# Splitting the ragged last row tile out of the TensorE software-pipeline loop in the binary-layer phase of a four-layer GNN kernel

A Trainium2 kernel in raw Bass, reviewed for correctness before it was run.

## The reference

~~~python
import numpy as np
import jax
import jax.numpy as jnp
def _softmax(x, axis=-1):
    return jax.nn.softmax(x, axis=axis)
def _gelu(x):
    return jax.nn.gelu(x, approximate=True)
def _silu(x):
    return jax.nn.silu(x)
def _sigmoid(x):
    return jax.nn.sigmoid(x)
def _layernorm(x, axis=-1, eps=1e-05):
    m = jnp.mean(x, axis=axis, keepdims=True)
    v = jnp.var(x, axis=axis, keepdims=True)
    return (x - m) / jnp.sqrt(v + eps)
def _scatter_add(tgt, idx, src, axis=0):
    return tgt.at[idx].add(src)
def _segment_sum(src, seg, n):
    return jax.ops.segment_sum(src, seg, n)
kernel_name = 'mk_adj_resnorm_d4_adj_r2_ca4e2f'
def setup_inputs(seed: int=0):
    np.random.seed(seed)
    _w = jnp.asarray
    def _rec_inputs():
        import jax
        import jax.numpy as jnp
        _gk = jax.random.key(seed)
        x = -0.0002928 + 1 * jax.random.normal(jax.random.fold_in(_gk, 1), (1354, 256), jnp.float32)
        _w = (1.0 + jnp.arange(1354, dtype=jnp.float32)) ** (-0.5)
        _w = _w / _w.mean()
        _pij = jnp.clip(0.0118168 * _w[:, None] * _w[None, :], 0.0, 1.0)
        _a = jax.random.uniform(jax.random.fold_in(_gk, 2), (1354, 1354)) < _pij
        _a = jnp.logical_or(_a, jnp.eye(1354, dtype=bool))
        _af = _a.astype(jnp.float32)
        _af = _af * jax.random.uniform(jax.random.fold_in(_gk, 3), (1354, 1354), jnp.float32, 0.05, 1)
        adj = _af
        return (x, adj)
    x, adj = _rec_inputs()
    def _L0_gnn_setup():
        import jax, jax.numpy as jnp
        import numpy as np
        def _bin_sign(v):
            return jnp.sign(v)
        def _bin_sign_z(v):
            return jnp.maximum(jnp.sign(v), 0.0)
        key = jax.random.key(seed)
        k1, k2, k3 = jax.random.split(key, 3)
        N, D_IN, D_OUT = (4096, 256, 256)
        x = jax.random.normal(k1, (N, D_IN), dtype=jnp.float32)
        support = jax.random.uniform(k2, (N, N), dtype=jnp.float32)
        weight = jax.random.normal(k3, (D_OUT, D_IN), dtype=jnp.float32)
        return {'x': x, 'support': support, 'weight': weight}
    _L0_gnn_all = _L0_gnn_setup()
    _L0_gnn_in = {k: v for k, v in _L0_gnn_all.items() if k in ('weight',)}
    del _L0_gnn_all
    def _L1_gnn_setup():
        import jax, jax.numpy as jnp
        import numpy as np
        N = 3072
        D_IN = 256
        D_OUT = 256
        DENSITY = 0.005
        key = jax.random.key(seed)
        ks = jax.random.split(key, 12)
        x = jax.random.normal(ks[0], (N, D_IN), dtype=jnp.float32)
        adj_a = (jax.random.uniform(ks[1], (N, N)) < DENSITY).astype(jnp.float32)
        adj_b = (jax.random.uniform(ks[2], (N, N)) < DENSITY).astype(jnp.float32)
        W_sa = jax.random.normal(ks[3], (D_IN, D_OUT), dtype=jnp.float32) * (1.414 / np.sqrt(D_IN + D_OUT))
        a_sa = jax.random.normal(ks[4], (1, 2 * D_OUT), dtype=jnp.float32) * (1.414 / np.sqrt(1 + 2 * D_OUT))
        stdv = 1.0 / np.sqrt(D_OUT)
        W_gcnb = jax.random.uniform(ks[5], (D_IN, D_OUT), minval=-stdv, maxval=stdv, dtype=jnp.float32)
        b_gcnb = jax.random.uniform(ks[6], (D_OUT,), minval=-stdv, maxval=stdv, dtype=jnp.float32)
        s = 1.0 / np.sqrt(2 * D_IN)
        Wa = jax.random.uniform(ks[7], (1, 2 * D_IN), minval=-s, maxval=s, dtype=jnp.float32)
        ba = jax.random.uniform(ks[8], (1,), minval=-s, maxval=s, dtype=jnp.float32)
        Wb = jax.random.uniform(ks[9], (1, 2 * D_IN), minval=-s, maxval=s, dtype=jnp.float32)
        bb = jax.random.uniform(ks[10], (1,), minval=-s, maxval=s, dtype=jnp.float32)
        return {'x': x, 'adj_a': adj_a, 'adj_b': adj_b, 'W_sa': W_sa, 'a_sa': a_sa, 'W_gcnb': W_gcnb, 'b_gcnb': b_gcnb, 'Wa': Wa, 'ba': ba, 'Wb': Wb, 'bb': bb}
    _L1_gnn_all = _L1_gnn_setup()
    _L1_gnn_in = {k: v for k, v in _L1_gnn_all.items() if k in ('W_sa', 'a_sa', 'W_gcnb', 'b_gcnb', 'Wa', 'ba', 'Wb', 'bb')}
    del _L1_gnn_all
    def _L2_gnn_setup():
        import jax, jax.numpy as jnp
        import numpy as np
        N = 4096
        F_IN = 256
        F_OUT = 256
        DENSITY = 0.01
        key = jax.random.key(seed)
        k_x, k_adj, k_w, k_b = jax.random.split(key, 4)
        input_features = jax.random.normal(k_x, (N, F_IN), dtype=jnp.float32)
        adj = (jax.random.uniform(k_adj, (N, N)) < DENSITY).astype(jnp.float32)
        idx = jnp.arange(N)
        adj = adj.at[idx, idx].set(1.0)
        W = jax.random.normal(k_w, (F_IN, F_OUT), dtype=jnp.float32) / np.sqrt(F_IN)
        b = jax.random.normal(k_b, (F_OUT,), dtype=jnp.float32) * 0.01
        return {'input_features': input_features, 'adj': adj, 'W': W, 'b': b}
    _L2_gnn_all = _L2_gnn_setup()
    _L2_gnn_in = {k: v for k, v in _L2_gnn_all.items() if k in ('W', 'b')}
    del _L2_gnn_all
    def _L3_gnn_setup():
        import jax, jax.numpy as jnp
        import numpy as np
        N = 4096
        D = 256
        L = 2
        NEG_SLOPE = 0.01
        def _gat_layer(x, W, adj):
            proj = x @ W
            Wh, Ws = jnp.split(proj, 2, axis=-1)
            scores = Wh @ Ws.T
            a = jax.nn.softmax(scores, axis=-1) * adj
            out = a @ Wh
            out = out + x
            return jax.nn.leaky_relu(out, NEG_SLOPE)
        key = jax.random.key(seed)
        k1, k2, k3 = jax.random.split(key, 3)
        inputs = jax.random.normal(k1, (N, D), dtype=jnp.float32)
        adj = jax.random.randint(k2, (N, N), 0, 2).astype(jnp.float32)
        W_stack = jax.random.normal(k3, (L, D, 2 * D), dtype=jnp.float32) * (1.0 / np.sqrt(D))
        return {'inputs': inputs, 'adj': adj, 'W_stack': W_stack}
    _L3_gnn_all = _L3_gnn_setup()
    _L3_gnn_in = {k: v for k, v in _L3_gnn_all.items() if k in ('W_stack',)}
    del _L3_gnn_all
    return {'x': x, 'adj': adj, 'L0_gnn_weight': _L0_gnn_in['weight'], 'L1_gnn_W_sa': _L1_gnn_in['W_sa'], 'L1_gnn_a_sa': _L1_gnn_in['a_sa'], 'L1_gnn_W_gcnb': _L1_gnn_in['W_gcnb'], 'L1_gnn_b_gcnb': _L1_gnn_in['b_gcnb'], 'L1_gnn_Wa': _L1_gnn_in['Wa'], 'L1_gnn_ba': _L1_gnn_in['ba'], 'L1_gnn_Wb': _L1_gnn_in['Wb'], 'L1_gnn_bb': _L1_gnn_in['bb'], 'L2_gnn_W': _L2_gnn_in['W'], 'L2_gnn_b': _L2_gnn_in['b'], 'L3_gnn_W_stack': _L3_gnn_in['W_stack']}
def reference(x, adj, L0_gnn_weight, L1_gnn_W_sa, L1_gnn_a_sa, L1_gnn_W_gcnb, L1_gnn_b_gcnb, L1_gnn_Wa, L1_gnn_ba, L1_gnn_Wb, L1_gnn_bb, L2_gnn_W, L2_gnn_b, L3_gnn_W_stack):
    import jax
    import jax.numpy as jnp
    def _L0_gnn_ref(x, support, weight):
        import jax, jax.numpy as jnp
        import numpy as np
        def _bin_sign(v):
            return jnp.sign(v)
        def _bin_sign_z(v):
            return jnp.maximum(jnp.sign(v), 0.0)
        bw = _bin_sign(weight)
        ba = _bin_sign_z(x)
        xw = ba @ bw.T
        out = support @ xw
        return jax.nn.relu(out)
    def _L1_gnn_ref(x, adj_a, adj_b, W_sa, a_sa, W_gcnb, b_gcnb, Wa, ba, Wb, bb):
        import jax, jax.numpy as jnp
        import numpy as np
        N = 3072
        D_IN = 256
        D_OUT = 256
        DENSITY = 0.005
        type_sum_a = adj_a @ x
        type_sum_b = adj_b @ x
        attn_a = jax.nn.sigmoid(jnp.concatenate([type_sum_a, x], axis=1) @ Wa.T + ba)
        attn_b = jax.nn.sigmoid(jnp.concatenate([type_sum_b, x], axis=1) @ Wb.T + bb)
        h = x @ W_sa
        Hd = h.shape[1]
        s_left = h @ a_sa[0, :Hd]
        s_right = h @ a_sa[0, Hd:]
        scores = s_left[:, None] + s_right[None, :]
        e = jnp.where(adj_a != 0, jnp.exp(-jax.nn.leaky_relu(scores, 0.01)), 0.0)
        attn = e / (jnp.sum(e, axis=1, keepdims=True) + 1e-05)
        x_a = attn @ h
        x_b = adj_b @ (x @ W_gcnb) + b_gcnb
        return jax.nn.sigmoid(attn_a * x_a + attn_b * x_b)
    def _L2_gnn_ref(input_features, adj, W, b):
        import jax, jax.numpy as jnp
        import numpy as np
        N = 4096
        F_IN = 256
        F_OUT = 256
        DENSITY = 0.01
        A = (adj != 0).astype(input_features.dtype)
        hidden = input_features @ W + b
        deg = jnp.sum(A, axis=0)
        return A @ hidden / deg[:, None]
    def _L3_gnn_ref(inputs, adj, W_stack):
        import jax, jax.numpy as jnp
        import numpy as np
        N = 4096
        D = 256
        L = 2
        NEG_SLOPE = 0.01
        def _gat_layer(x, W, adj):
            proj = x @ W
            Wh, Ws = jnp.split(proj, 2, axis=-1)
            scores = Wh @ Ws.T
            a = jax.nn.softmax(scores, axis=-1) * adj
            out = a @ Wh
            out = out + x
            return jax.nn.leaky_relu(out, NEG_SLOPE)
        x = inputs
        for l in range(W_stack.shape[0]):
            x = _gat_layer(x, W_stack[l], adj)
        return x
    x = _layernorm(x + _L0_gnn_ref(x, adj, L0_gnn_weight), axis=-1)
    x = _layernorm(x + _L1_gnn_ref(x, adj, adj, L1_gnn_W_sa, L1_gnn_a_sa, L1_gnn_W_gcnb, L1_gnn_b_gcnb, L1_gnn_Wa, L1_gnn_ba, L1_gnn_Wb, L1_gnn_bb), axis=-1)
    x = _layernorm(x + _L2_gnn_ref(x, adj, L2_gnn_W, L2_gnn_b), axis=-1)
    x = _layernorm(x + _L3_gnn_ref(x, adj, L3_gnn_W_stack), axis=-1)
    return x
_drawn_inputs = setup_inputs
def setup_inputs(seed=0):
    import zlib
    import numpy as np
    out = dict(_drawn_inputs(seed))
    spreads = {}
    factors = {'L1_gnn_a_sa': 8.0, 'L1_gnn_b_gcnb': 8.0, 'L2_gnn_b': 8.0, 'L3_gnn_W_stack': 2.689}
    for name, (base, spread) in spreads.items():
        noise = np.random.default_rng([zlib.crc32(name.encode()), seed]).standard_normal(out[name].shape)
        drawn = base * np.exp(spread * noise) if base else spread * noise
        out[name] = jnp.asarray(drawn.astype(out[name].dtype))
    for name, factor in factors.items():
        out[name] = (out[name] * factor).astype(out[name].dtype)
    return out
~~~

## The kernel before

This version deadlocked:

~~~text
DeadlockException: Deadlock detected!
simulate(): machine quiescent with 6 timeline(s) still parked — deadlock:
  core 0 I-1150: parked on SemWait { wait: SyncWait { sync_type: semaphore, id: 179, ant_name: Some("adjT_banks_read"), wait_mode: sem_ge_reg, wait_value: None, wait_reg: Some("DVE_tmp_1147") }, receive_overhead_ns: 11 }
  core 0 I-184: parked on SemWait { wait: SyncWait { sync_type: semaphore, id: 126, ant_name: Some("binary_var_ready"), wait_mode: sem_ge_reg, wait_value: None, wait_reg: Some("Pool_tmp_181") }, receive_overhead_ns: 35 }
  core 0 I-3186: parked on SemWait { wait: SyncWait { sync_type: semaphore, id: 172, ant_name: Some("gat2_xs_ready"), wait_mode: sem_ge_reg, wait_value: None, wait_reg: Some("SP_tmp_119") }, receive_overhead_ns: 0 }
  core 0 I-3190: parked on DeviceAcquire { device: Engine { engine: Pool, component: WAIT_STAGE }, role: OTHER, parts: DeviceParts { mask: 65535, mode: 0 } }
  core 0 I-3214: parked on SemWait { wait: SyncWait { sync_type: semaphore, id: 178, ant_name: Some("adjT_turned"), wait_mode: sem_ge_reg, wait_value: None, wait_reg: Some("Activation_tmp_575") }, receive_overhead_ns: 4 }
  core 0 I-3289: parked on SemWait { wait: SyncWait { sync_type: semaphore, id: 101, ant_name: Some("adj_in_even"), wait_mode: sem_ge_reg, wait_value: None, wait_reg: Some("PE_tmp_2272") }, receive_overhead_ns: 12 }
  The program has branches, so an instruction said to be still to come may never run.
[cut]
~~~

Parts that the change does not touch are left out, as marked.

~~~python
from contextlib import ExitStack
import concourse.bass as bass
from concourse import mybir
F32 = mybir.dt.float32
F32R = mybir.dt.float32r
BF16 = mybir.dt.bfloat16
ALU = mybir.AluOpType
ACT = mybir.ActivationFunctionType
AX = mybir.AxisListType
P = 128
BANK = 512
LN_EPS = 1e-5
ATTN_EPS = 1e-5
SLOPE = 0.01
MASKED = -3.0e38
class Count:
    def __init__(self, sem, credit=0):
        self.sem, self.credit = sem, credit
    def done(self, n):
        return n + self.credit
    def room(self, i):
        return i + 1
class Chain:
    def __init__(self, eng, sem, steps, i):
        self.eng, self.sem, self.base, self.steps, self.n = eng, sem, i * steps, steps, 0
    def link(self, ins):
        self.n += 1
        assert self.n <= self.steps
        ins.then_inc(self.sem, 1)
        self.eng.wait_ge(self.sem, self.base + self.n)
def pipeline(eng, tiles, stages):
    deep = max(lag for _, lag in stages)
    def step(s, parity, lo, hi):
        for stage, lag in stages:
            if lo - lag >= 0 and hi - lag < tiles:
                stage(s - lag, (parity - lag) % 2)
    first = deep + (tiles - deep) % 2
    for s in range(first):
        step(s, s % 2, s, s)
    with eng.Fori(0, (tiles - first) // 2) as turn:
        for d in range(2):
            step(turn * 2 + (first + d), (first + d) % 2, first, tiles - 1)
    for s in range(tiles, tiles + deep):
        step(s, s % 2, s, s)
def gnn_stack(nc, x, adj, w0, w_sa, a_sa, w_gcn, b_gcn, wa, ba, wb, bb, w2, b2, w3, out):
    N, D = x.shape
    T = -(-N // P)
    FULL = N // P
    TAIL = N - FULL * P
    NP = T * P
    KD = D // P
    assert D == 2 * P and T - FULL == 1 and w3.shape[0] == 2
    CH = [(c, min(c + BANK, N)) for c in range(0, N, BANK)]
    EB = BANK // P
    def kk(k):
        return P if k < FULL else TAIL
    ctx = ExitStack()
    with ctx:
        ctx.enter_context(nc.allow_non_contiguous_dma(reason="weight vectors as columns"))
        def sb(name, shape, dt=F32):
            return ctx.enter_context(nc.sbuf_tensor(name, shape, dt))
        def sem(name, credit=0):
            s = Count(ctx.enter_context(nc.semaphore(name)), credit)
            counts.append(s)
            return s
        counts = []
        adjT = sb("adjT", [P, T, NP])
        x_all = sb("x_all", [P, T, D])
        feats = sb("feats", [P, T, 2, D + 2])
        xs = sb("xs", [P, 2, D])
        xTs = sb("xTs", [P, 2, KD, P])
        vbuf = sb("vbuf", [P, 2, D])
        proj_s = sb("proj_s", [P, 2, 2 * D])
        WhTs = sb("WhTs", [P, 2, KD, P])
        ident = sb("ident", [P, P])
        identb = sb("identb", [P, P], BF16)
        W1 = sb("W1", [P, KD, 2 * D])
        Wcol = sb("Wcol", [P, KD, 6])
        nwl = sb("nwl", [P, KD])
        WLb = sb("WLb", [P, KD, P])
        W2 = sb("W2", [P, KD, D])
        W3 = sb("W3", [P, 2, KD, 2 * D])
        b1b = sb("b1b", [P, D])
        b2b = sb("b2b", [P, D])
        babb = sb("babb", [P, 2])
        hbab = sb("hbab", [P, 2])
        hattn = sb("hattn", [P, T, 2])
        nsr = sb("nsr", [P, T, 1])
        nsl = sb("nsl", [P, NP])
        deg = sb("deg", [P, T])
        rdeg = sb("rdeg", [P, T])
        padone = sb("padone", [P, 1])
        nhalf = sb("nhalf", [P, 1])
        stats = sb("stats", [P, 2, 6])
        mv = sb("mv", [P, 2, 2])
        veps = sb("veps", [P, 2, 1])
        rstd = sb("rstd", [P, 2, 1])
        att_in = sb("att_in", [P, 2, 2])
        att_t = sb("att_t", [P, 2, 2])
        att = sb("att", [P, 2, 2])
        den = sb("den", [P, 2, 1])
        rden = sb("rden", [P, 2, 1])
        idle = sb("idle", [P, 1])
        negmax = sb("negmax", [P, 2, 1])
        esum = sb("esum", [P, 2, 1])
        SLOT = T * D * 4
        arena = sb("arena", [P, 7 * T * D])
        base = nc.sbuf_base - 7 * SLOT
        def at(name, slot, shape, dt=F32, skip=0):
            return nc.alloc_sbuf_tensor_at(name, shape, dt, offset=base + slot * SLOT + skip)
        adj_rows = at("adj_rows", 0, [P, 2, NP])
        xw = at("xw", 1, [P, T, D], F32R)
        hi = at("hi", 2, [P, 2, T, P], F32R)
        lo = at("lo", 3, [P, 2, T, P], F32R)
        adjTs = at("adjTs", 0, [P, 2, T, P])
        escore = at("escore", 1, [P, 2, T, P])
        eT = at("eT", 3, [P, 2, T, P])
        hid = at("hid", 4, [P, T, 2 * D], F32R)
        maskT = at("maskT", 2, [P, 2, T, P], F32R)
        probs = at("probs", 2, [P, 2, NP])
        probsT = at("probsT", 3, [P, 2, T, P])
        WT = [at("WT0", 0, [P, 2 * KD, NP]), at("WT1", 4, [P, 2 * KD, NP])]
        x1 = at("x1", 6, [P, T, D])
        w0n = at("w0n", 4, [P, KD, D])
        w0neg = at("w0neg", 5, [P, KD, D], BF16)
        KB = 2 * KD * D
        w0s = at("w0s", 6, [P, KD, D], BF16)
        w0T = at("w0T", 6, [P, KD, D], BF16, KB)
        pos = at("pos", 6, [P, 2, D], BF16, 2 * KB)
        posT = at("posT", 6, [P, 2, KD, P], BF16, 3 * KB)
        a_b = at("a_b", 6, [P, 2 * D], F32, 4 * KB)
        junk = sb("junk", [P, D])
        psum = ctx.enter_context(nc.psum_tensor("psum", [P, 8, BANK], F32))
        Wh = [feats[:, :, 0, 0:D], feats[:, :, 1, 0:D]]
        def bank(b, lo_=0, hi_=BANK):
            return psum[:, b, lo_:hi_]
        def bankb(b):
            return psum[:, b, :].bitcast(BF16)
        adj_in_tail = sem("adj_in_tail")
        adj_in = [sem("adj_in_even"), sem("adj_in_odd")]
        x_in, w0_in, w_in, a_in, col_in = sem("x_in"), sem("w0_in"), sem("w_in"), sem("a_in"), sem("col_in")
        pads_zero = sem("pads_zero")
        out_done = [sem("out_done_even", 16), sem("out_done_odd", 16)]
        dve_setup, consts_ready = sem("dve_setup"), sem("consts_ready")
        ident_ready, w0_signed, w0T_ps, w0T_ready = sem("ident_ready"), sem("w0_signed"), sem("w0T_ps"), sem("w0T_ready")
        cols_ready = sem("cols_ready")
        pos_ready, pos_ps, posT_ready, xw_ps, xw_ready = (
            sem("pos_ready"), sem("pos_ps", 2), sem("posT_ready", 2), sem("xw_ps", 2), sem("xw_ready", 2))
        class Phase:
            def __init__(s, n):
                s.agg_done = sem(n + "_agg_done", 2)
                s.acc_read = sem(n + "_acc_read", 2)
                s.fin_chain = sem(n + "_fin_chain")
                s.var_ready = sem(n + "_var_ready")
                s.rstd_ready = sem(n + "_rstd_ready")
                s.xs_ready = sem(n + "_xs_ready")
                s.x_stored = sem(n + "_x_stored", 2)
                s.xs_turned = sem(n + "_xs_turned", 2)
                s.xT_ready = sem(n + "_xT_ready", 1)
                s.proj_done = sem(n + "_proj_done", 2)
                s.proj_ready = sem(n + "_proj_ready", 1)
        A, B, C, D1, D2 = (Phase(n) for n in ("binary", "attn", "mean", "gat1", "gat2"))
        BANKS_T = -(-T // EB)
        adjT_turned = sem("adjT_turned", 2 * BANKS_T)
        adjT_banks_read = sem("adjT_banks_read", BANKS_T)
        hi_ready, lo_ready = sem("hi_ready"), sem("lo_ready")
        bprep_adj, bprep_mask, bprep_score, bprep_exp = (
            sem("stationary_adj_ready"), sem("mask_ready"), sem("score_ready"), sem("exp_ready"))
        aggz_done, score_chain, pool_chain = sem("aggz_done", 2), sem("score_chain"), sem("pool_chain")
        att_in_ready, att_ready, gate_in_ready, gate_ready = (
            sem("att_in_ready"), sem("att_ready"), sem("gate_in_ready"), sem("gate_ready"))
        deg_ready = sem("deg_ready")
        hid_chain = sem("hid_chain")
        mask_ready = sem("mean_mask_ready")
        class Gat:
            def __init__(s, n):
                s.WhTs_ready = sem(n + "_WhTs_ready")
                s.scores_done = sem(n + "_scores_done", 2)
                s.max_ready = sem(n + "_max_ready", 1)
                s.probs_ready = sem(n + "_probs_ready", 1)
                s.turned = sem(n + "_turned", 2)
                s.probsT_ready = sem(n + "_probsT_ready", 1)
        G = [Gat("g1"), Gat("g2")]
        class Turn:
            def __init__(s, n):
                s.proj_s_ready = sem(n + "_proj_s_ready", 1)
                s.turned = sem(n + "_WT_turned", 2)
                s.WT_ready = sem(n + "_WT_ready", 1)
        TC, TD = Turn("mean"), Turn("gat1")
        block = ctx.enter_context(nc.Block())
        def credits(eng, *cs):
            for c in cs:
                eng.sem_inc(c.sem, c.credit)
        @block.sync
        def _(sp):
            sp.dma_start(x_all[:, 0:FULL, :], x[0:FULL * P, :].rearrange("(t p) d -> p t d", p=P)).then_inc(x_in.sem, 16)
            sp.dma_start(w0n[:, :, :], w0.rearrange("(k p) d -> p k d", p=P)).then_inc(w0_in.sem, 16)
            def load_rows(i, p):
                sp.wait_ge(adjT_turned.sem, (i + 1) * BANKS_T)
                sp.dma_start(adj_rows[:, p, 0:N], adj[i * P:(i + 1) * P, :] if isinstance(i, int) else
                             adj[bass.ds(i * P, P), :]).then_inc(adj_in[p].sem, 16)
            sp.wait_ge(pads_zero.sem, 1)
            with sp.Fori(0, FULL // 2) as pair:
                load_rows(pair * 2, 0)
                load_rows(pair * 2 + 1, 1)
# ... lines 206 to 208 left out
            def store(i, p):
                sp.wait_ge(D2.xs_ready.sem, D2.xs_ready.done(i + 1))
                sp.dma_start(out[bass.ds(i * P, P), :], xs[:, p, :]).then_inc(out_done[p].sem, 16)
            with sp.Fori(0, FULL // 2) as pair:
                store(pair * 2, 0)
                store(pair * 2 + 1, 1)
# ... lines 215 to 219 left out
        def _(pool):
# ... lines 221 to 234 left out
            def store_x(ph, dst):
# ... lines 236 to 238 left out
                return stage
            pipeline(pool, T, [(rsqrt(A), 1), (store_x(A, x_all), 1)])
            def prep(i, p):
                if isinstance(i, int) and i == 0:
# ... lines 243 to 248 left out
                nc.gpsimd.tensor_scalar(escore[:, p, :, :], adjTs[:, p, :, :], 0.0, MASKED, ALU.is_equal,
                                        ALU.mult).then_inc(bprep_mask.sem, 1)
            pipeline(pool, T, [(prep, 0), (rsqrt(B), 1), (store_x(B, x_all), 1)])
            pipeline(pool, T, [(rsqrt(C), 1), (store_x(C, x_all), 1)])
            def stage_WhT(g, t, wt, done):
                def stage(i, p):
# ... lines 255 to 258 left out
                return stage
            pipeline(pool, T, [(stage_WhT(G[0], TC, WT[0], None), 0), (store_x(D1, x1), 2)])
            pipeline(pool, T, [(stage_WhT(G[1], TD, WT[1], None), 0), (rsqrt(D2), 2)])
        @block.scalar
        def _(act):
# ... lines 264 to 287 left out
            def pos_evac(i, p):
                act.wait_ge(pos_ps.sem, pos_ps.done(i + 1))
                act.wait_ge(xw_ps.sem, xw_ps.room(i))
                nc.scalar.activation(posT[:, p, :, :], bankb(5 + p)[:, 0:D].rearrange("p (k n) -> p k n", k=KD),
                                     ACT.Copy).then_inc(posT_ready.sem, 1)
            pipeline(act, T, [(pos_evac, 0)])
            def xT_evac(ph, b):
                def stage(i, p):
# ... lines 296 to 300 left out
            def adj_evac(i, p):
                act.wait_ge(A.agg_done.sem, A.agg_done.room(i))
                for g in range(BANKS_T):
# ... lines 304 to 308 left out
                    last.then_inc(adjT_banks_read.sem, 1)
            pipeline(act, T, [(xT_evac(A, 5), 3), (adj_evac, 0)])
            def exp_scores(i, p):
                act.wait_ge(bprep_score.sem, i + 1)
                act.wait_ge(B.agg_done.sem, B.agg_done.room(i))
                nc.scalar.activation(eT[:, p, :, :], escore[:, p, :, :], ACT.Exp).then_inc(bprep_exp.sem, 1)
            def gates(i, p):
# ... lines 316 to 318 left out
                nc.scalar.activation(vbuf[:, p, :], vbuf[:, p, :], ACT.Tanh, scale=0.5).then_inc(gate_ready.sem, 1)
            pipeline(act, T, [(xT_evac(B, 5), 3), (exp_scores, 0), (gates, 1)])
            def proj_evac(ph, t, wh):
                def stage(i, p):
# ... lines 323 to 327 left out
            def WT_evac(t, wt, b):
# ... lines 329 to 332 left out
                return stage
            pipeline(act, T, [(WT_evac(TC, WT[0], 6), 4), (xT_evac(C, 5), 3), (proj_evac(C, TC, Wh[0]), 3)])
            def exp_row(g):
                def stage(i, p):
# ... lines 337 to 340 left out
                return stage
            pipeline(act, T, [(xT_evac(D1, 7), 3), (exp_row(G[0]), 0), (proj_evac(D1, TD, Wh[1]), 3), (WT_evac(TD, WT[1], 7), 3)])
            pipeline(act, T, [(exp_row(G[1]), 0)])
        @block.vector
        def _(dve):
# ... lines 346 to 366 left out
            def xw_evac(i, p):
                dve.wait_ge(xw_ps.sem, xw_ps.done(i + 1))
                nc.vector.tensor_copy(xw[:, bass.ds(i, 1), :], bank(3 + p, 0, D).unsqueeze(1)).then_inc(xw_ready.sem, 1)
            pipeline(dve, T, [(positive, 0), (xw_evac, 1)])
            dve.wait_ge(a_in.sem, 16)
            dve.wait_ge(w_in.sem, 16 * 9)
# ... lines 373 to 410 left out
            def evac_a(i, p):
# ... lines 412 to 418 left out
                nc.vector.tensor_copy(nsl[:, bass.ds(i * P, P)], bank(6, P, 2 * P)).then_inc(A.proj_ready.sem, 1)
            pipeline(dve, T, [(lower_bits, 0), (evac_a, 3), (finish_a, 1)])
            def scores_b(i, p):
                c = Chain(dve, score_chain.sem, 1, i)
# ... lines 423 to 434 left out
                nc.vector.scalar_tensor_tensor(out=att_in[:, p:p + 1, :], in0=bank(p, D, D + 2).unsqueeze(1), scalar=0.5,
                                               in1=hattn[:, bass.ds(i, 1), :], op0=ALU.mult, op1=ALU.add).then_inc(att_in_ready.sem, 1)
                c.link(nc.vector.tensor_tensor(vbuf[:, p, :], bank(p, 0, D), b1b[:, :], ALU.add))
                dve.wait_ge(att_ready.sem, i + 1)
                c.link(nc.vector.tensor_scalar(att[:, p, :], att_t[:, p, :], 0.5, 0.5, ALU.mult, ALU.add))
                c.link(nc.vector.tensor_scalar(vbuf[:, p, :], vbuf[:, p, :], att[:, p, 1:2], None, ALU.mult))
                dve.wait_ge(B.agg_done.sem, B.agg_done.done(i + 1))
                c.link(nc.vector.tensor_scalar(den[:, p, :], bank(2 + p, D, D + 1), ATTN_EPS, None, ALU.add))
                c.link(nc.vector.reciprocal(rden[:, p, :], den[:, p, :]))
                c.link(nc.vector.tensor_tensor(rden[:, p, :], rden[:, p, :], att[:, p, 0:1], ALU.mult))
                nc.vector.scalar_tensor_tensor(out=vbuf[:, p, :], in0=bank(2 + p, 0, D), scalar=rden[:, p, :], in1=vbuf[:, p, :],
                                               op0=ALU.mult, op1=ALU.add).then_inc(gate_in_ready.sem, 1)
                dve.wait_ge(gate_ready.sem, i + 1)
                c.link(nc.vector.tensor_scalar(vbuf[:, p, :], vbuf[:, p, :], 0.5, 0.5, ALU.mult, ALU.add))
                c.link(nc.vector.tensor_tensor(vbuf[:, p:p + 1, :], vbuf[:, p:p + 1, :], x_all[:, bass.ds(i, 1), :], ALU.add))
                norm(B, i, p, c, xs_free(B))
            def evac_b(i, p):
                c = Chain(dve, hid_chain.sem, 2, i)
                dve.wait_ge(B.proj_done.sem, B.proj_done.done(i + 1))
                ins = nc.vector.tensor_tensor(junk[:, :], bank(7, 0, D), b2b[:, :], ALU.add)
                ins.then_inc(B.proj_ready.sem, 1)
                dve.wait_ge(B.proj_ready.sem, B.proj_ready.done(i + 1))
                c.link(nc.vector.tensor_copy(hid[:, bass.ds(i, 1), 0:D], junk[:, :].unsqueeze(1)))
                c.link(nc.vector.tensor_tensor(hid[:, bass.ds(i, 1), D:2 * D], junk[:, :].unsqueeze(1),
                                               hid[:, bass.ds(i, 1), 0:D].bitcast(F32), ALU.subtract))
            pipeline(dve, T, [(scores_b, 0), (evac_b, 3), (finish_b, 1)])
            for k in range(T):
                nc.vector.tensor_scalar(probs[:, 0, 0:N], adjT[:, k, 0:N], 0.0, 0.0, ALU.not_equal, ALU.add,
                                        accum_out=deg[:, k:k + 1]).then_inc(deg_ready.sem, 1)
                dve.wait_ge(deg_ready.sem, k + 1)
            nc.vector.tensor_tensor(deg[:, FULL:T], deg[:, FULL:T], padone[:, :], ALU.add).then_inc(deg_ready.sem, 1)
            dve.wait_ge(deg_ready.sem, T + 1)
            nc.vector.reciprocal(rdeg[:, :], deg[:, :]).then_inc(deg_ready.sem, 1)
            dve.wait_ge(deg_ready.sem, T + 2)
            def mask(i, p):
                dve.wait_ge(C.agg_done.sem, C.agg_done.room(i))
                nc.vector.tensor_scalar(maskT[:, p, :, :], adjT[:, :, bass.ds(i * P, P)], 0.0, None,
                                        ALU.not_equal).then_inc(mask_ready.sem, 1)
            def finish_c(i, p):
                c = Chain(dve, C.fin_chain.sem, 4, i)
                dve.wait_ge(C.agg_done.sem, C.agg_done.done(i + 1))
                r = rdeg[:, bass.ds(i, 1)]
                c.link(nc.vector.scalar_tensor_tensor(out=vbuf[:, p:p + 1, :], in0=bank(3 + p, 0, D).unsqueeze(1), scalar=r,
                                                      in1=x_all[:, bass.ds(i, 1), :], op0=ALU.mult, op1=ALU.add))
                c.link(nc.vector.scalar_tensor_tensor(out=vbuf[:, p, :], in0=bank(3 + p, D, 2 * D), scalar=r, in1=vbuf[:, p, :],
                                                      op0=ALU.mult, op1=ALU.add))
                norm(C, i, p, c, xs_free(C))
            pipeline(dve, T, [(mask, 0), (finish_c, 1)])
            nc.vector.memset(probs[:, :, N:NP], 0.0).then_inc(pads_zero.sem, 1)
            def turn_evac(g):
                def stage(i, p):
                    dve.wait_ge(g.turned.sem, g.turned.done(i + 1))
                    nc.vector.tensor_tensor(probsT[:, p, :, :], psum[:, 3:3 + BANKS_T, :].rearrange("p b (k n) -> p (b k) n", n=P)[:, 0:T, :],
                                            adjT[:, :, bass.ds(i * P, P)], ALU.mult).then_inc(g.probsT_ready.sem, 1)
                return stage
            def row_max(g):
                def stage(i, p):
                    dve.wait_ge(g.scores_done.sem, g.scores_done.done(i + 1))
                    nc.vector.tensor_reduce(negmax[:, p, :], psum[:, 0:len(CH), :].rearrange("p b n -> p (b n)")[:, 0:N], AX.X,
                                            ALU.max, negate=True).then_inc(g.max_ready.sem, 1)
                return stage
            def gat_out(ph, c, i, p, xin):
                dve.wait_ge(ph.agg_done.sem, ph.agg_done.done(i + 1))
                c.link(nc.vector.reciprocal(rden[:, p, :], esum[:, p, :]))
                ins = nc.vector.scalar_tensor_tensor(out=vbuf[:, p:p + 1, :], in0=bank(6, 0, D).unsqueeze(1), scalar=rden[:, p, :],
                                                     in1=xin[:, bass.ds(i, 1), :], op0=ALU.mult, op1=ALU.add)
                ins.then_inc(ph.acc_read.sem, 1)
                dve.wait_ge(ph.acc_read.sem, ph.acc_read.done(i + 1))
            def finish_d1(i, p):
                c = Chain(dve, D1.fin_chain.sem, 1, i)
                gat_out(D1, c, i, p, x_all)
                xs_free(D1)(i, p)
                nc.vector.scalar_tensor_tensor(out=xs[:, p, :], in0=vbuf[:, p, :], scalar=SLOPE, in1=vbuf[:, p, :],
                                               op0=ALU.mult, op1=ALU.max).then_inc(D1.xs_ready.sem, 1)
            pipeline(dve, T, [(turn_evac(G[0]), 1), (row_max(G[0]), 0), (finish_d1, 1)])
            def out_free(i, p):
                dve.wait_ge(out_done[p].sem, (i - p) * 8 + 16)
            def finish_d2(i, p):
                c = Chain(dve, D2.fin_chain.sem, 5, i)
                if isinstance(i, int) and i == 0:
                    dve.wait_ge(D1.x_stored.sem, D1.x_stored.done(T))
                gat_out(D2, c, i, p, x1)
                c.link(nc.vector.scalar_tensor_tensor(out=vbuf[:, p, :], in0=vbuf[:, p, :], scalar=SLOPE, in1=vbuf[:, p, :],
                                                      op0=ALU.mult, op1=ALU.max))
                c.link(nc.vector.tensor_tensor(vbuf[:, p:p + 1, :], vbuf[:, p:p + 1, :], x_all[:, bass.ds(i, 1), :], ALU.add))
                norm(D2, i, p, c, out_free)
            pipeline(dve, T, [(turn_evac(G[1]), 1), (row_max(G[1]), 0), (finish_d2, 1)])
        @block.tensor
        def _(pe):
            credits(pe, adjT_turned, xw_ps, pos_ps, aggz_done, TC.turned, TD.turned)
            for ph in (A, B, C, D1, D2):
                credits(pe, ph.agg_done, ph.xs_turned, ph.proj_done)
            for g in G:
                credits(pe, g.scores_done, g.turned)
            pe.wait_ge(ident_ready.sem, 2)
            pe.wait_ge(w0_signed.sem, 1)
            w0T_v = bankb(7)[:, 0:KD * D].rearrange("p (k n) -> p k n", k=KD)
            for o in range(KD):
                for k in range(KD):
                    last = nc.tensor.transpose(w0T_v[:, k, o * P:(o + 1) * P], w0s[:, o, k * P:(k + 1) * P], identb[:, :])
            last.then_inc(w0T_ps.sem, 1)
            def pos_turn(i, p):
                pe.wait_ge(pos_ready.sem, i + 1)
                pe.wait_ge(posT_ready.sem, posT_ready.room(i))
                for k in range(KD):
                    last = nc.tensor.transpose(bankb(5 + p)[:, k * P:(k + 1) * P], pos[:, p, k * P:(k + 1) * P], identb[:, :])
                last.then_inc(pos_ps.sem, 1)
            def xw_mm(i, p):
                if isinstance(i, int) and i == 0:
                    pe.wait_ge(w0T_ready.sem, 1)
                pe.wait_ge(posT_ready.sem, posT_ready.done(i + 1))
                pe.wait_ge(xw_ready.sem, xw_ready.room(i))
                for k in range(KD):
                    last = nc.tensor.matmul(bank(3 + p, 0, D), posT[:, p, k, :], w0T[:, k, :], start=(k == 0), stop=(k == KD - 1))
                last.then_inc(xw_ps.sem, 1)
            pipeline(pe, T, [(pos_turn, 0), (xw_mm, 1)])
            def adj_turn(i, p):
                if isinstance(i, int) and i == FULL:
                    pe.wait_ge(adj_in_tail.sem, 32)
                else:
                    pe.wait_ge(adj_in[p].sem, (i - p) * 8 + 16)
                for g in range(BANKS_T):
                    pe.wait_ge(adjT_banks_read.sem, i * BANKS_T + g + 1)
                    for k in range(g * EB, min(g * EB + EB, T)):
                        last = nc.tensor.transpose(bank(g, (k % EB) * P, (k % EB) * P + P), adj_rows[:, p, k * P:(k + 1) * P],
                                                   ident[:, :])
                    last.then_inc(adjT_turned.sem, 1)
            def turn_x(ph, b, after=None):
                def stage(i, p):
                    pe.wait_ge(ph.xs_ready.sem, i + 1)
                    if after is None:
                        pe.wait_ge(ph.xT_ready.sem, ph.xT_ready.room(i))
                    else:
                        pe.wait_ge(after.WT_ready.sem, after.WT_ready.room(i))
                    for k in range(KD):
                        last = nc.tensor.transpose(bank(b, k * P, (k + 1) * P), xs[:, p, k * P:(k + 1) * P], ident[:, :])
                    last.then_inc(ph.xs_turned.sem, 1)
                return stage
            def agg_a(i, p):
                pe.wait_ge(lo_ready.sem, i + 1)
                if isinstance(i, int) and i == 0:
                    pe.wait_ge(xw_ready.sem, xw_ready.done(T))
                pe.wait_ge(A.xs_ready.sem, i - 1) if not (isinstance(i, int) and i < 2) else None
                for k in range(T):
                    for part in (hi, lo):
                        last = nc.tensor.matmul(bank(3 + p, 0, D), part[0:kk(k), p, k, :], xw[0:kk(k), k, :],
                                                start=(k == 0 and part is hi), stop=(k == T - 1 and part is lo))
                last.then_inc(A.agg_done.sem, 1)
            def proj_a(i, p):
                if isinstance(i, int) and i == 0:
                    pe.wait_ge(cols_ready.sem, 1)
                pe.wait_ge(A.xT_ready.sem, A.xT_ready.done(i + 1))
                pe.wait_ge(A.proj_ready.sem, A.proj_ready.room(i))
                for k in range(KD):
                    nc.tensor.matmul(bank(7), xTs[:, p, k, :], W1[:, k, :], start=(k == 0), stop=(k == KD - 1))
                for k in range(KD):
                    nc.tensor.matmul(bank(6, 0, 5), xTs[:, p, k, :], Wcol[:, k, 0:5], start=(k == 0), stop=(k == KD - 1))
                for k in range(KD):
                    last = nc.tensor.matmul(bank(6, P, 2 * P), WLb[:, k, :], xTs[:, p, k, :], start=(k == 0), stop=(k == KD - 1))
                last.then_inc(A.proj_done.sem, 1)
            pipeline(pe, T, [(turn_x(A, 5), 3), (adj_turn, 0), (proj_a, 3), (agg_a, 1)])
            def agg_z(i, p):
                if isinstance(i, int) and i == 0:
                    pe.wait_ge(A.proj_ready.sem, A.proj_ready.done(T))
                pe.wait_ge(bprep_adj.sem, i + 1)
                if not (isinstance(i, int) and i < 2):
                    pe.wait_ge(gate_in_ready.sem, i - 1)
                for k in range(T):
                    last = nc.tensor.matmul(bank(p, 0, D + 2), adjTs[0:kk(k), p, k, :], feats[0:kk(k), k, 0, :],
                                            start=(k == 0), stop=(k == T - 1))
                last.then_inc(aggz_done.sem, 1)
            def agg_h(i, p):
                pe.wait_ge(bprep_exp.sem, i + 1)
                for k in range(T):
                    last = nc.tensor.matmul(bank(2 + p, 0, D + 1), eT[0:kk(k), p, k, :], feats[0:kk(k), k, 1, 0:D + 1],
                                            start=(k == 0), stop=(k == T - 1))
                last.then_inc(B.agg_done.sem, 1)
            def proj_b(i, p):
                pe.wait_ge(B.xT_ready.sem, B.xT_ready.done(i + 1))
                pe.wait_ge(B.proj_ready.sem, B.proj_ready.room(i))
                for k in range(KD):
                    last = nc.tensor.matmul(bank(7, 0, D), xTs[:, p, k, :], W2[:, k, :], start=(k == 0), stop=(k == KD - 1))
                last.then_inc(B.proj_done.sem, 1)
            pipeline(pe, T, [(turn_x(B, 5), 3), (agg_z, 1), (proj_b, 3), (agg_h, 1)])
            def agg_c(i, p):
                if isinstance(i, int) and i == 0:
                    pe.wait_ge(hid_chain.sem, 2 * T)
                pe.wait_ge(mask_ready.sem, i + 1)
                if not (isinstance(i, int) and i < 2):
                    pe.wait_ge(C.xs_ready.sem, i - 1)
                for k in range(T):
                    last = nc.tensor.matmul(bank(3 + p), maskT[0:kk(k), p, k, :], hid[0:kk(k), k, :],
                                            start=(k == 0), stop=(k == T - 1))
                last.then_inc(C.agg_done.sem, 1)
            def proj_d(ph, t, l):
                def stage(i, p):
                    pe.wait_ge(ph.xT_ready.sem, ph.xT_ready.done(i + 1))
                    pe.wait_ge(t.proj_s_ready.sem, t.proj_s_ready.room(i))
                    for k in range(KD):
                        last = nc.tensor.matmul(bank(7), xTs[:, p, k, :], W3[:, l, k, :], start=(k == 0), stop=(k == KD - 1))
                    last.then_inc(ph.proj_done.sem, 1)
                return stage
            def turn_w(t, b):
                def stage(i, p):
                    pe.wait_ge(t.proj_s_ready.sem, t.proj_s_ready.done(i + 1))
                    pe.wait_ge(t.WT_ready.sem, t.WT_ready.room(i))
                    for m in range(2 * KD):
                        last = nc.tensor.transpose(bank(b, m * P, (m + 1) * P), proj_s[:, p, m * P:(m + 1) * P], ident[:, :])
                    last.then_inc(t.turned.sem, 1)
                return stage
            pipeline(pe, T, [(turn_w(TC, 6), 4), (turn_x(C, 5), 3), (agg_c, 1), (proj_d(C, TC, 0), 3)])
            def scores(g, wt, t):
                def stage(i, p):
                    if isinstance(i, int) and i == 0:
                        pe.wait_ge(t.WT_ready.sem, t.WT_ready.done(T))
                    pe.wait_ge(g.WhTs_ready.sem, i + 1)
                    pe.wait_ge(g.probs_ready.sem, g.probs_ready.room(i))
                    for b, (c0, c1) in enumerate(CH):
                        for k in range(KD):
                            last = nc.tensor.matmul(bank(b, 0, c1 - c0), WhTs[:, p, k, :], wt[:, KD + k, c0:c1],
                                                    start=(k == 0), stop=(k == KD - 1))
                    last.then_inc(g.scores_done.sem, 1)
                return stage
            def turn_probs(g):
                def stage(i, p):
                    pe.wait_ge(pads_zero.sem, 2)
                    pe.wait_ge(g.probs_ready.sem, g.probs_ready.done(i + 1))
                    pe.wait_ge(g.probsT_ready.sem, g.probsT_ready.room(i))
                    for k in range(T):
                        last = nc.tensor.transpose(bank(3 + k // EB, (k % EB) * P, (k % EB) * P + P),
                                                   probs[:, p, k * P:(k + 1) * P], ident[:, :])
                    last.then_inc(g.turned.sem, 1)
                return stage
            def agg_d(ph, g, wh):
                def stage(i, p):
                    pe.wait_ge(g.probsT_ready.sem, g.probsT_ready.done(i + 1))
                    pe.wait_ge(ph.acc_read.sem, i + 2)
                    for k in range(T):
                        last = nc.tensor.matmul(bank(6, 0, D), probsT[0:kk(k), p, k, :], wh[0:kk(k), k, :],
                                                start=(k == 0), stop=(k == T - 1))
                    last.then_inc(ph.agg_done.sem, 1)
                return stage
            pipeline(pe, T, [(turn_probs(G[0]), 1), (turn_x(D1, 7, TD), 3), (scores(G[0], WT[0], TC), 0), (proj_d(D1, TD, 1), 3),
                             (agg_d(D1, G[0], Wh[0]), 1), (turn_w(TD, 7), 3)])
            pipeline(pe, T, [(turn_probs(G[1]), 1), (scores(G[1], WT[1], TD), 0), (agg_d(D2, G[1], Wh[1]), 1)])
_INS = ['x', 'adj', 'L0_gnn_weight', 'L1_gnn_W_sa', 'L1_gnn_a_sa', 'L1_gnn_W_gcnb', 'L1_gnn_b_gcnb', 'L1_gnn_Wa',
        'L1_gnn_ba', 'L1_gnn_Wb', 'L1_gnn_bb', 'L2_gnn_W', 'L2_gnn_b', 'L3_gnn_W_stack']
def kernel(**inputs):
    import numpy as _np
    import concourse.bacc as _bacc
    from concourse import mybir as _mybir
    from concourse.bass_utils import run_bass_kernel_spmd as _run
    nc = _bacc.Bacc("TRN2", target_bir_lowering=False, num_devices=1)
    arrays, args = {}, []
    for name in _INS:
        a = _np.ascontiguousarray(inputs[name])
        arrays[f"in_{name}_dram"] = a
        args.append(nc.dram_tensor(f"in_{name}_dram", a.shape, _mybir.dt.from_np(a.dtype), kind="ExternalInput").ap())
    out = nc.dram_tensor("out_0_dram", inputs["x"].shape, _mybir.dt.float32, kind="ExternalOutput").ap()
    gnn_stack(nc, *args, out)
    r = _run(nc, [arrays], core_ids=[0])
    return r.results[0]["out_0_dram"]
~~~

## The change

The adjacency has 1354 rows, so its eleventh row tile is short, arrives by its own DMAs and signals its own semaphore, `adj_in_tail`. The change gives `pipeline` an `apart` argument that takes the last tiles out of the hardware loop and emits their steps as straight-line code with Python integer indices. The TensorE pipeline that transposes adjacency rows uses `apart=1`, so its tail branch is chosen while the code is generated. All other pipelines keep the default and emit what they did before.

~~~diff
--- before.py
+++ after.py
@@ -27,21 +27,22 @@
         self.n += 1
         assert self.n <= self.steps
         ins.then_inc(self.sem, 1)
         self.eng.wait_ge(self.sem, self.base + self.n)
-def pipeline(eng, tiles, stages):
+def pipeline(eng, tiles, stages, apart=0):
+    end = tiles - apart
     deep = max(lag for _, lag in stages)
     def step(s, parity, lo, hi):
         for stage, lag in stages:
             if lo - lag >= 0 and hi - lag < tiles:
                 stage(s - lag, (parity - lag) % 2)
-    first = deep + (tiles - deep) % 2
+    first = deep + (end - deep) % 2
     for s in range(first):
         step(s, s % 2, s, s)
-    with eng.Fori(0, (tiles - first) // 2) as turn:
+    with eng.Fori(0, (end - first) // 2) as turn:
         for d in range(2):
-            step(turn * 2 + (first + d), (first + d) % 2, first, tiles - 1)
-    for s in range(tiles, tiles + deep):
+            step(turn * 2 + (first + d), (first + d) % 2, first, end - 1)
+    for s in range(end, tiles + deep):
         step(s, s % 2, s, s)
 def gnn_stack(nc, x, adj, w0, w_sa, a_sa, w_gcn, b_gcn, wa, ba, wb, bb, w2, b2, w3, out):
     N, D = x.shape
     T = -(-N // P)
@@ -591,9 +592,9 @@
                     nc.tensor.matmul(bank(6, 0, 5), xTs[:, p, k, :], Wcol[:, k, 0:5], start=(k == 0), stop=(k == KD - 1))
                 for k in range(KD):
                     last = nc.tensor.matmul(bank(6, P, 2 * P), WLb[:, k, :], xTs[:, p, k, :], start=(k == 0), stop=(k == KD - 1))
                 last.then_inc(A.proj_done.sem, 1)
-            pipeline(pe, T, [(turn_x(A, 5), 3), (adj_turn, 0), (proj_a, 3), (agg_a, 1)])
+            pipeline(pe, T, [(turn_x(A, 5), 3), (adj_turn, 0), (proj_a, 3), (agg_a, 1)], apart=1)
             def agg_z(i, p):
                 if isinstance(i, int) and i == 0:
                     pe.wait_ge(A.proj_ready.sem, A.proj_ready.done(T))
                 pe.wait_ge(bprep_adj.sem, i + 1)
~~~

## The check

The check is the build for the chip, then a run in the instruction-level simulator with its race detector on. The run must end, and the outputs must be finite and agree with the reference within bounds. The ways it can end:

A. it passes
B. a data race: two accesses to the same memory (SBUF, PSUM or DRAM) that nothing orders, a PSUM bank conflict among them
C. a semaphore race: a wait that different increments can meet, or an increment or clear that is not ordered with a wait and can change what the wait sees
D. deadlock or hang: instructions wait on each other for ever, whether the build finds the cycle, the simulator stops, or the run times out
E. NaN or inf turns up in an output or on the way
F. wrong values: finite, but they differ from the reference by more than the check allows
G. a read of memory that was never written or still holds another tile's data, or an access out of bounds
H. the build refuses the kernel: no space, an operand or instruction that the hardware rules do not allow, or a check of the builder such as low-precision accumulation
I. the chip stops the program with an error

## The review, before the run

**Numbers.** N=1354 gives T=11, FULL=10, TAIL=74, BANKS_T=3.

**Cause of the old deadlock.** With `deep=3`, `first` was 3 and the PE loop covered s=3..10. Tile 10 was therefore a register expression, and `isinstance(i, int) and i == FULL` was false. PE waited for `adj_in[0]` ≥ 10·8+16 = 96. Only five even loads exist, so it stops at 80. This matches the `adj_in_even` park.

**New schedule.** `end=10` and `first = 3+(7%2) = 4`.
- Steps 0..3 are unrolled, `Fori(0,3)` covers 4..9, and `range(10,14)` is unrolled.
- Each of the four stages gets tiles 0..10 exactly once. Lag 3 runs at s=3..13, lag 1 at 1..11, lag 0 at 0..10.
- Parity in the loop is `(4+d)%2`, which agrees with s. The guard `hi - lag < tiles` holds at hi=9.
- With `apart=0`, `end == tiles`, so other calls are unchanged.

**Tail tile.** `adj_turn(10)` now waits `adj_in_tail` ≥ 32. The loading lines are hidden, but SP was parked on `gat2_xs_ready`, so it had issued them. Partitions 74–127 of slot 0 keep row tile 8, which is finite. Contractions over the last tile use `kk(k)`=74, and `deg` reads only columns 0:N.

**Counts in phase A.**
- `adj_turn(10)`, g=2 needs `adjT_banks_read` ≥ 33, which is 3 credits plus 30 reads of tiles 0..9.
- `agg_a(2)` is now an integer and still waits `A.xs_ready` ≥ 1.
- `proj_a(0)` is now an integer too, so its `cols_ready` wait is really emitted; before, it was skipped. DVE, ACT and Pool had all reached their phase A loops at the old stop, so the setup increment should already have happened.

**Order of engines in phase A.** In PE step s, `turn_x(s-3)` needs `finish_a(s-3)` from DVE step s-2. `proj_a(s-3)` needs the ACT evacuation at the head of ACT step s. `agg_a(s-1)` needs `lower_bits(s-1)`. There is no cycle.

**Later phases, not reached before.**
- B: `agg_z` reuses bank p after `gate_in_ready` ≥ i-1. `agg_h` reuses bank 2+p through `bprep_exp`, and `scores_b(i)` follows `finish_b(i-2)` on DVE.
- C: `agg_c(0)` waits `hid_chain` ≥ 22, which is two links per tile. Banks 3+p are freed by `C.xs_ready`.
- D: bank 7 passes from `turn_x` to `proj_d` to `turn_w`, ordered by `xT_ready`, `proj_s_ready` and `WT_ready`. Bank 6 is guarded by `acc_read` ≥ i+2 with 2 credits. Scores use banks 0–2 and transposes use 3–5.
- Output: `out_free` at i=10 wants 96, which is the credit of 16 plus five even stores.
- The chain lengths shown are consistent: `finish_c` 4 and `finish_d2` 5 both imply two links in `norm`.

**Least trusted place.** `finish_d2` has lag 1 in a pipeline whose `first` is 1, so its tile 0 is a register and the `D1.x_stored.done(T)` wait is never emitted. It protects `x1` and the reuse of `xs`. Another chain covers it. PE scores for G[1] wait `WhTs_ready`, which Pool increments after its last D1 store in program order. DVE sees that through `scores_done`, and later through `rstd_ready`. Pool's queue is strict FIFO (PSUM page of the Trainium skill), so a later completion should imply the earlier store. `xw_mm(0)` skips `w0T_ready` in the same way, but that stretch had already run.

**Aliases.** Arena slots 0–6 change owner between phases. Each visible handover follows PE order or a DVE wait. The `prep(0)` wait is hidden, but Pool's last `store_x(A)` already waits on `xs_ready`, hence on all of `agg_a`.

**Numerics.** The hi/lo splits keep F32R error small. Masked scores exponentiate to zero. Score columns stop at N, and `probs` pads are zeroed before `turn_probs`.

**Residual risk.** It lies in hidden bodies and in phases B to D, which this run never exercised.

Chances: A 66%, B 12%, C 3%, D 8%, E 2%, F 5%, G 2%, H 1%, I 1%.

Forecast: A

## The result

The version passed the check.

## Why

**What the pair of runs decides.** The earlier version deadlocked and this one passes. The diff touches only `pipeline` and one call, so how the steps of that PE pipeline are split is what mattered.

In the old schedule `first = 3 + (11-3)%2 = 3`, and four turns covered s=3..10. Step 10 was turn 3 with d=1, so tile 10 was a register. The test `isinstance(i, int) and i == FULL` was therefore false.

PE took `pe.wait_ge(adj_in[p].sem, (i - p) * 8 + 16)`, which asks for 96. The only even loads shown lie in SP's `with sp.Fori(0, FULL // 2) as pair`, earlier in SP's stream than the store wait where it parked. Those five loads give 80, and nothing shown after them could raise the count. ACT on `adjT_turned` and DVE on `adjT_banks_read` stood downstream of PE.

**The new schedule.** `end = tiles - apart` is 10 and `first = deep + (end - deep) % 2` is 4. Three turns cover 4..9, and `for s in range(end, tiles + deep)` emits 10..13 with integers. Tile 10 then takes `pe.wait_ge(adj_in_tail.sem, 32)`.

Two small slips would have broken it:
- With `first` still computed from `tiles`, it is 3, three turns cover 3..8, and the epilogue begins at 10. Step 9 disappears, and with it the transpose of tile 9.
- With the guard `hi - lag < tiles` changed to `end`, `adj_turn(10)` would be dropped.

**Row buffers.** `sp.wait_ge(adjT_turned.sem, (i + 1) * BANKS_T)` has six credits, so load i starts after tiles 0..i-2 are transposed. Even and odd loads have their own semaphores, so a count cannot be met by the other buffer's load.

**Transpose banks.** Tile 10 at g=2 needs `adjT_banks_read` 33, which is three credits and 30 reads.

**Short tile.** The aggregations use `kk(k)`=74 on the last tile. `padone` is added to `deg[:, FULL:T]` before the reciprocal; without it the pad columns, if zero as `pads_zero` suggests, would give 1/0.

**Skipped first-tile wait.** `finish_d2(0)` runs at s=1 inside the loop, so its `D1.x_stored` wait is never emitted. The detector raised nothing. The likely order is Pool's D1 stores, then `stage_WhT(G[1], ...)`, whose left-out body presumably raises `g.WhTs_ready`, then PE scores, `g.scores_done`, and `agg_done` in `gat_out`.

**Not settled.**
- The new schedule also makes `proj_a(0)` an integer, so its `cols_ready` wait is emitted for the first time. The old version's run reported no race there.
- The write of `w0T`, which `xw_mm(0)` reads and whose wait is also skipped, is in left-out lines.
- The numerical margin is not shown.

## On a chip

The pass is a simulator result, and no chip run is shown. The cover for `x1` needs a later Pool instruction's completion to imply that earlier Pool stores have landed. The Trainium skill's GPSIMD Engine Reference says each core takes its next instruction when its share of the last is finished, which fits that, but it also warns that consecutive Pool instructions are no barrier between cores.

## The review in hindsight

The review was right, and two steps decided it. It first derived the old failure from numbers: "PE waited for `adj_in[0]` ≥ 10·8+16 = 96. Only five even loads exist, so it stops at 80." It then recounted the new schedule, "`Fori(0,3)` covers 4..9, and `range(10,14)` is unrolled", and checked that each stage still gets every tile once.

It also looked at other integer-only branches. That turned up the wait in `proj_a(0)`, newly emitted by the change, and the one in `finish_d2(0)`, missing before and after it, and for the latter it traced another ordering chain before accepting it.

One argument was thinner than the rest: `xw_mm(0)` was accepted because "that stretch had already run". It names no chain that orders `w0T`. The lines that write `w0T` are left out above, so no better proof was available. The short tile's `padone` term, which guards the reciprocal of `deg`, was not mentioned.

## What to carry to other kernels

When one function emits both unrolled steps and a hardware loop of several turns, a branch that needs `isinstance(i, int)` to be true exists, in each stage, only for the tiles whose step (tile plus lag) falls outside the loop. Work out `first` and the loop range with the real tile count, and check each special tile, first and last, against them. After splitting tiles off a loop, recount that every stage gets every tile once, and list the waits that have newly appeared or are still skipped. For a skipped wait, look for another chain that orders the same memory, and emit the wait if none is found.
